# Key-packing matmuls read the loaded fp32 adjacency rows directly through a bf16 view; ACT keeps only the neighbour count, and the load, count and pack handshakes are rearranged

A Trainium2 kernel in raw Bass, reviewed for correctness before it was run.

## The reference

~~~python
import numpy as np
import jax
import jax.numpy as jnp
def _softmax(x, axis=-1):
    return jax.nn.softmax(x, axis=axis)
def _gelu(x):
    return jax.nn.gelu(x, approximate=True)
def _silu(x):
    return jax.nn.silu(x)
def _sigmoid(x):
    return jax.nn.sigmoid(x)
def _layernorm(x, axis=-1, eps=1e-05):
    m = jnp.mean(x, axis=axis, keepdims=True)
    v = jnp.var(x, axis=axis, keepdims=True)
    return (x - m) / jnp.sqrt(v + eps)
def _scatter_add(tgt, idx, src, axis=0):
    return tgt.at[idx].add(src)
def _segment_sum(src, seg, n):
    return jax.ops.segment_sum(src, seg, n)
kernel_name = 'mk_adj_preln_d2_adj_r2_505a44'
def setup_inputs(seed: int=0):
    np.random.seed(seed)
    _w = jnp.asarray
    def _rec_inputs():
        import jax
        import jax.numpy as jnp
        _gk = jax.random.key(seed)
        x = -0.0002928 + 1 * jax.random.normal(jax.random.fold_in(_gk, 1), (4096, 256), jnp.float32)
        _a = jax.random.bernoulli(jax.random.fold_in(_gk, 2), 0.000976562, (4096, 4096))
        _af = _a.astype(jnp.float32)
        adj = _af
        return (x, adj)
    x, adj = _rec_inputs()
    def _L0_gnn_setup():
        import jax, jax.numpy as jnp
        import numpy as np
        N = 4096
        D_IN = 256
        D_OUT = 256
        NEG_BIG = -9000000000000000.0
        key = jax.random.key(seed)
        kx, ka, kw, kb, kn, ke = jax.random.split(key, 6)
        x = jax.random.normal(kx, (N, D_IN), dtype=jnp.float32)
        adj = (jax.random.uniform(ka, (N, N)) > 0.9).astype(jnp.float32)
        stdv = 1.0 / np.sqrt(D_OUT)
        weight = jax.random.uniform(kw, (D_IN, D_OUT), minval=-stdv, maxval=stdv, dtype=jnp.float32)
        bias = jax.random.uniform(kb, (D_OUT,), minval=-stdv, maxval=stdv, dtype=jnp.float32)
        node_w = jax.random.uniform(kn, (D_IN, 1), minval=-1.0, maxval=1.0, dtype=jnp.float32)
        stdv_e = 1.0 / np.sqrt(D_IN)
        edge_w = jax.random.uniform(ke, (D_IN, D_IN), minval=-stdv_e, maxval=stdv_e, dtype=jnp.float32)
        return {'x': x, 'adj': adj, 'weight': weight, 'bias': bias, 'node_w': node_w, 'edge_w': edge_w}
    _L0_gnn_all = _L0_gnn_setup()
    _L0_gnn_in = {k: v for k, v in _L0_gnn_all.items() if k in ('weight', 'bias', 'node_w', 'edge_w')}
    del _L0_gnn_all
    def _L1_gnn_setup():
        import jax, jax.numpy as jnp
        import numpy as np
        KAPPA = -1.0
        EPS = 1e-10
        N, D_IN, D_OUT = (4096, 256, 256)
        def _artan_k(x):
            sc = np.sqrt(-KAPPA)
            return jnp.arctanh(jnp.clip(sc * x, -1.0 + 1e-07, 1.0 - 1e-07)) / sc
        def _tan_k(x):
            sc = np.sqrt(-KAPPA)
            return jnp.tanh(sc * x) / sc
        def _clamp_abs(x, eps=EPS):
            return jnp.where(x >= 0, 1.0, -1.0) * jnp.maximum(jnp.abs(x), eps)
        def _norm(x):
            return jnp.sqrt(jnp.maximum(jnp.sum(x * x, axis=-1, keepdims=True), EPS * EPS))
        def mobius_matvec(W, x):
            x_norm = _norm(x)
            mx = x @ W
            mx_norm = _norm(mx)
            res = _tan_k(mx_norm / x_norm * _artan_k(x_norm)) * (mx / mx_norm)
            return jnp.where(mx_norm <= EPS, 0.0, res)
        def mobius_scalar_mul(r, x):
            x_norm = _norm(x)
            return _tan_k(r * _artan_k(x_norm)) * (x / x_norm)
        def weighted_midpoint_lincomb(A, X):
            gamma = jnp.maximum(2.0 / (1.0 + KAPPA * jnp.sum(X * X, axis=-1, keepdims=True)), 1e-15)
            denom = _clamp_abs(A @ (gamma - 1.0))
            nom = A @ (gamma * X)
            two_mean = nom / denom
            sq = jnp.sum(two_mean * two_mean, axis=-1, keepdims=True)
            a_mean = two_mean / (1.0 + jnp.sqrt(jnp.maximum(1.0 + KAPPA * sq, EPS)))
            alpha = jnp.sum(A, axis=-1, keepdims=True)
            return mobius_scalar_mul(alpha, a_mean)
        def logmap0(x):
            xn = _norm(x)
            return _artan_k(xn) * x / xn
        def expmap0(u):
            un = _norm(u)
            return _tan_k(un) * u / un
        key = jax.random.key(seed)
        k1, k2, k3 = jax.random.split(key, 3)
        X = jax.random.normal(k1, (N, D_IN), dtype=jnp.float32) * 0.001
        A_hat = jax.random.uniform(k2, (N, N), dtype=jnp.float32) / N
        W = jax.random.normal(k3, (D_IN, D_OUT), dtype=jnp.float32) * 0.01
        return {'X': X, 'A_hat': A_hat, 'W': W}
    _L1_gnn_all = _L1_gnn_setup()
    _L1_gnn_in = {k: v for k, v in _L1_gnn_all.items() if k in ('W',)}
    del _L1_gnn_all
    return {'x': x, 'adj': adj, 'L0_gnn_weight': _L0_gnn_in['weight'], 'L0_gnn_bias': _L0_gnn_in['bias'], 'L0_gnn_node_w': _L0_gnn_in['node_w'], 'L0_gnn_edge_w': _L0_gnn_in['edge_w'], 'L1_gnn_W': _L1_gnn_in['W']}
def reference(x, adj, L0_gnn_weight, L0_gnn_bias, L0_gnn_node_w, L0_gnn_edge_w, L1_gnn_W):
    import jax
    import jax.numpy as jnp
    def _L0_gnn_ref(x, adj, weight, bias, node_w, edge_w):
        import jax, jax.numpy as jnp
        import numpy as np
        N = 4096
        D_IN = 256
        D_OUT = 256
        NEG_BIG = -9000000000000000.0
        node_att = jax.nn.softmax(x @ node_w, axis=0)
        h = x @ edge_w
        e = h @ h.T
        e = jnp.where(adj > 0, e, NEG_BIG)
        edge_att = jax.nn.softmax(e, axis=1)
        combined_att = node_att * edge_att
        support = x @ weight
        output = adj * combined_att @ support
        return output + bias
    def _L1_gnn_ref(X, A_hat, W):
        import jax, jax.numpy as jnp
        import numpy as np
        KAPPA = -1.0
        EPS = 1e-10
        N, D_IN, D_OUT = (4096, 256, 256)
        def _artan_k(x):
            sc = np.sqrt(-KAPPA)
            return jnp.arctanh(jnp.clip(sc * x, -1.0 + 1e-07, 1.0 - 1e-07)) / sc
        def _tan_k(x):
            sc = np.sqrt(-KAPPA)
            return jnp.tanh(sc * x) / sc
        def _clamp_abs(x, eps=EPS):
            return jnp.where(x >= 0, 1.0, -1.0) * jnp.maximum(jnp.abs(x), eps)
        def _norm(x):
            return jnp.sqrt(jnp.maximum(jnp.sum(x * x, axis=-1, keepdims=True), EPS * EPS))
        def mobius_matvec(W, x):
            x_norm = _norm(x)
            mx = x @ W
            mx_norm = _norm(mx)
            res = _tan_k(mx_norm / x_norm * _artan_k(x_norm)) * (mx / mx_norm)
            return jnp.where(mx_norm <= EPS, 0.0, res)
        def mobius_scalar_mul(r, x):
            x_norm = _norm(x)
            return _tan_k(r * _artan_k(x_norm)) * (x / x_norm)
        def weighted_midpoint_lincomb(A, X):
            gamma = jnp.maximum(2.0 / (1.0 + KAPPA * jnp.sum(X * X, axis=-1, keepdims=True)), 1e-15)
            denom = _clamp_abs(A @ (gamma - 1.0))
            nom = A @ (gamma * X)
            two_mean = nom / denom
            sq = jnp.sum(two_mean * two_mean, axis=-1, keepdims=True)
            a_mean = two_mean / (1.0 + jnp.sqrt(jnp.maximum(1.0 + KAPPA * sq, EPS)))
            alpha = jnp.sum(A, axis=-1, keepdims=True)
            return mobius_scalar_mul(alpha, a_mean)
        def logmap0(x):
            xn = _norm(x)
            return _artan_k(xn) * x / xn
        def expmap0(u):
            un = _norm(u)
            return _tan_k(un) * u / un
        XW = mobius_matvec(W, X)
        AXW = weighted_midpoint_lincomb(A_hat, XW)
        return expmap0(jax.nn.relu(logmap0(AXW)))
    h = jnp.maximum(_layernorm(x, axis=-1), 0.0)
    x = x + _L0_gnn_ref(h, adj, L0_gnn_weight, L0_gnn_bias, L0_gnn_node_w, L0_gnn_edge_w)
    h = jnp.maximum(_layernorm(x, axis=-1), 0.0)
    x = x + _L1_gnn_ref(h, adj, L1_gnn_W)
    return x
_drawn_inputs = setup_inputs
def setup_inputs(seed=0):
    import zlib
    import numpy as np
    out = dict(_drawn_inputs(seed))
    spreads = {}
    factors = {'L0_gnn_weight': 8.0, 'L0_gnn_node_w': 8.0, 'L0_gnn_edge_w': 8.0}
    for name, (base, spread) in spreads.items():
        noise = np.random.default_rng([zlib.crc32(name.encode()), seed]).standard_normal(out[name].shape)
        drawn = base * np.exp(spread * noise) if base else spread * noise
        out[name] = jnp.asarray(drawn.astype(out[name].dtype))
    for name, factor in factors.items():
        out[name] = (out[name] * factor).astype(out[name].dtype)
    return out
~~~

## The kernel before

This version passed the check below.

Parts that the change does not touch are left out, as marked.

~~~python
import math
from contextlib import ExitStack
import concourse.bass as bass
from concourse import mybir
P = 128
ALU = mybir.AluOpType
ACT = mybir.ActivationFunctionType
F32 = mybir.dt.float32
BF16 = mybir.dt.bfloat16
F16 = mybir.dt.float16
I32 = mybir.dt.int32
AX = mybir.AxisListType.X
RMAX = bass.bass_isa.ReduceOp.max
RADD = bass.bass_isa.ReduceOp.add
LN_EPS = 1e-5
EPS = 1e-10
CLIP = 1.0 - 1e-7
CLIP32 = 1.0 - 2.0 ** -23
ATCLIP = 0.5 * math.log((1.0 + CLIP32) / (1.0 - CLIP32))
NEG_BIG = -9000000000000000.0
GB = 4
SLOTS = 16
BPW = 3
TILES = 5
def gnn_program(nc, x, adj, weight, bias, node_w, edge_w, W1, out):
    N, D = x.shape
    NB = N // P
    NG = NB // GB
    assert NG % 2 == 0 and NG >= 4
    KD = D // P
    DY = D + 1
    DYP = DY + 3
    CH = 512
    NCH = N // CH
    WORK = 30240
    P0_AT = 23500
    KEY = 256
    BITS = N // KEY
    UNITS = 2
    UW = N // UNITS
    GT = GB * TILES
    EW = TILES * P
    EXP = 127 + 8
    MASK = -(1 << 23)
    TPC = CH // P
    table_h = nc.dram_tensor("table_h", [N, D], F32, kind="Internal").ap()
    table_y = nc.dram_tensor("table_y", [N, DYP], F32, kind="Internal").ap()
    rows = lambda t: t.rearrange("(b p) d -> p b d", p=P)
    x_r, out_r, th_r, ty_r = rows(x), rows(out), rows(table_h), rows(table_y)
    with ExitStack() as ctx:
        def sb(name, shape, dt=F32):
            return ctx.enter_context(nc.sbuf_tensor(name, shape, dt))
        def sem(name):
            return ctx.enter_context(nc.semaphore(name))
        bank = [ctx.enter_context(nc.psum_tensor(f"bank{i}", [P, CH], F32)) for i in range(8)]
# ... lines 56 to 61 left out
        GXW = 3 * D // 2
# ... lines 63 to 81 left out
        work = sb("work", [P, WORK])
        def arena(off, *shape, dt=F32):
            n = 1
            for s in shape:
                n *= s
            words = n if dt == F32 else (n + 1) // 2
            v = work[:, off:off + words]
            if dt != F32:
                v = v.bitcast(dt)
            if len(shape) == 2:
                v = v.rearrange("p (a b) -> p a b", a=shape[0])
# ... lines 93 to 200 left out
        MEAN, VAR, STD, RSTD, NMR = (cs(k) for k in range(15, 20))
        BATCHES = ((0, 1, 2, 3), (4, 5, 6), (7,))
# ... lines 203 to 284 left out
        A = {n: sem("ga_" + n) for n in (
            "hn", "staged", "stage_free", "setT", "setTc", "adj", "x", "done", "gT", "gTc", "scores",
            "masked", "max", "exp", "weights", "pt", "ptc", "agg", "aggc", "aggT", "aggTc", "proj")}
        def ga_sp(e):
            e.dma_start(hn, th_r).then_inc(A["hn"], 16)
            with e.Fori(0, NB) as i:
                e.wait_ge(A["done"], i + 1)
                e.dma_start(ad, adj[bass.ds(i * P, P), :]).then_inc(A["adj"], 16)
                e.dma_start(xr, x[bass.ds(i * P, P), :]).then_inc(A["x"], 16)
            e.wait_ge(A["done"], NB + 1)
        def ga_dve(d):
# ... lines 296 to 302 left out
            with d.Fori(0, NB) as i:
                d.wait_ge(A["adj"], 16 * (i + 1))
                d.tensor_scalar(em, ad, 0.0, NEG_BIG, ALU.is_le, ALU.mult)
                d.drain()
                for c in range(NCH):
                    d.wait_ge(A["scores"], NCH * i + c + 1)
                    d.tensor_tensor(em[:, c * CH:(c + 1) * CH], em[:, c * CH:(c + 1) * CH],
                                    bank[c % 2][:, :], ALU.add).then_inc(A["masked"], 1)
                d.drain()
                d.tensor_reduce(sc[:, 0:1], em, AX, ALU.max)
                d.drain()
                d.tensor_scalar(sc[:, 1:2], sc[:, 0:1], -1.0, None, ALU.mult)
                d.drain().then_inc(A["max"], 1)
                d.wait_ge(A["exp"], i + 1)
                d.tensor_tensor(em, em, ad, ALU.mult)
                d.drain().then_inc(A["weights"], 1)
                d.reciprocal(sc[:, 3:4], sc[:, 2:3])
                d.wait_ge(A["x"], 16 * (i + 1))
                d.tensor_tensor(xr, xr, bias_bc[:, :], ALU.add)
                d.drain()
                d.tensor_tensor(sc[:, 4:5], sc[:, 3:4], natt[:, bass.ds(i, 1)], ALU.mult)
                d.drain()
                d.wait_ge(A["proj"], i + 1)
                d.scalar_tensor_tensor(x1[:, bass.ds(i, 1), :], bank[7][:, 0:D], sc[:, 4:5], xr, ALU.mult, ALU.add)
                d.drain().then_inc(A["done"], 1)
        def ga_pe(t):
            t.sem_inc(A["stage_free"], 1)
            with t.Fori(0, NB) as i:
                t.wait_ge(A["staged"], i + 1)
                t.wait_ge(A["setTc"], i + 1)
                for c in range(KD):
                    last = t.transpose(bank[2][:, c * P:(c + 1) * P], stg[:, c * P:(c + 1) * P], ident[:, :])
                t.drain().then_inc(A["stage_free"], 1)
                t.sem_inc(A["setT"], 1)
            t.wait_ge(A["setTc"], NB + 1)
            with t.Fori(0, NB) as i:
                for r in range(KD):
                    for c in range(KD):
                        last = t.matmul(bank[2][:, r * P:(r + 1) * P], rhs_g[:, c, r * P:(r + 1) * P],
                                        hnT[:, c, bass.ds(i * P, P)], start=(c == 0), stop=(c == KD - 1))
                last.then_inc(A["gT"], 1)
                t.wait_ge(A["gTc"], i + 1)
                for c in range(NCH):
                    t.wait_ge(A["masked"], NCH * i + c + 1)
                    for k in range(KD):
                        last = t.matmul(bank[c % 2][:, :], gT[:, k, :], hnT[:, k, c * CH:(c + 1) * CH],
                                        start=(k == 0), stop=(k == KD - 1))
                    last.then_inc(A["scores"], 1)
                t.wait_ge(A["weights"], i + 1)
                def add_chunk(c):
                    t.wait_ge(A["ptc"], NCH * i + c + 1)
                    for q in range(TPC):
                        n = c * TPC + q
                        last = t.matmul(bank[5][:, 0:D], pt[:, c % 2, q * P:(q + 1) * P], hn[:, n, :],
                                        start=(n == 0), stop=(n == NB - 1))
                    return last
                for c in range(NCH):
                    for q in range(TPC):
                        n = c * TPC + q
                        last = t.transpose(bank[3 + c % 2][:, q * P:(q + 1) * P], em[:, n * P:(n + 1) * P],
                                           ident[:, :])
                    last.then_inc(A["pt"], 1)
                    if c:
                        add_chunk(c - 1)
                add_chunk(NCH - 1).then_inc(A["agg"], 1)
                t.wait_ge(A["aggc"], i + 1)
                for k in range(KD):
                    last = t.transpose(bank[6][:, k * P:(k + 1) * P], ag[:, k * P:(k + 1) * P], ident[:, :])
                last.then_inc(A["aggT"], 1)
                t.wait_ge(A["aggTc"], i + 1)
                for k in range(KD):
                    last = t.matmul(bank[7][:, 0:D], agT[:, k, :], w0[:, k, :], start=(k == 0), stop=(k == KD - 1))
                last.then_inc(A["proj"], 1)
        def ga_act(a):
            a.sem_inc(A["setTc"], 1)
            with a.Fori(0, NB) as t:
                a.wait_ge(A["setT"], t + 1)
                for c in range(KD):
                    a.activation(hnT[:, c, bass.ds(t * P, P)], bank[2][:, c * P:(c + 1) * P], ACT.Copy)
                a.drain().then_inc(A["setTc"], 1)
            with a.Fori(0, NB) as i:
                a.wait_ge(A["gT"], i + 1)
                a.activation(gT.rearrange("p a b -> p (a b)"), bank[2][:, 0:D], ACT.Copy).then_inc(A["gTc"], 1)
                a.wait_ge(A["max"], i + 1)
                a.activation(em, em, ACT.Exp, bias=sc[:, 1:2], accum_out=sc[:, 2:3]).then_inc(A["exp"], 1)
                for c in range(NCH):
                    a.wait_ge(A["pt"], NCH * i + c + 1)
                    a.activation(pt[:, c % 2, :], bank[3 + c % 2][:, :], ACT.Copy).then_inc(A["ptc"], 1)
                a.wait_ge(A["agg"], i + 1)
                a.activation(ag, bank[5][:, 0:D], ACT.Copy).then_inc(A["aggc"], 1)
                a.wait_ge(A["aggT"], i + 1)
                a.activation(agT.rearrange("p a b -> p (a b)"), bank[6][:, 0:D], ACT.Copy).then_inc(A["aggTc"], 1)
        adu, o = arena(0, 2, UNITS, UW)
        abf, o = arena(o, UNITS, UW, dt=BF16)
        gat, o = arena(o, 2 * GT, D)
        gat = gat.rearrange("p (k n) d -> p k n d", k=2)
        wid, o = arena(o, BITS, P, dt=BF16)
        idb, o = arena(o, P, dt=BF16)
        iokb, o = arena(o, KEY, dt=BF16)
        upper, o = arena(o, P, dt=BF16)
        iow, o = arena(o, EW, dt=F16)
        iok, o = arena(o, KEY)
        posc, o = arena(o, TILES)
        t16, o = arena(o, 2, GB, SLOTS)
        ia, o = arena(o, GB, SLOTS)
        ib, o = arena(o, GB, SLOTS)
        wf, o = arena(o, GB, SLOTS)
        cf, o = arena(o, GB, SLOTS)
        tp, o = arena(o, GB, SLOTS)
        r1, o = arena(o, GB, SLOTS)
        e48, o = arena(o, GB, BPW * SLOTS)
        s16, o = arena(o, GB, SLOTS)
        nv, o = arena(o, 2, GB)
        nvb, o = arena(o, GB, dt=BF16)
        cnt, o = arena(o, 2, GB, UNITS)
        ends, o = arena(o, 2, GB)
        vt, o = arena(o, GB, 2 * SLOTS + 2, dt=F16)
        oh, o = arena(o, 2 * GT, SLOTS)
        oh = oh.rearrange("p (k n) s -> p k n s", k=2)
        rr, o = arena(o, GT)
        jt, o = arena(o, GT, SLOTS)
        jj, o = arena(o, GT)
        ixf, o = arena(o, 2, GT)
        ee, o = arena(o, 2, GT)
        es, o = arena(o, GB, SLOTS)
        sm, o = arena(o, 6, GB)
        pr, o = arena(o, GB, SLOTS)
        e3, o = arena(o, GT, 4, dt=BF16)
        m3, o = arena(o, GB, 4, dt=BF16)
        pe_, o = arena(o, GT)
        ot, o = arena(o, GT, P, dt=BF16)
        otp, o = arena(o, GT, P)
        am1, o = arena(o, GB, EW, dt=BF16)
        assert o <= WORK, o
        xr2 = xs
        flat = front[:, :, :].rearrange("p a n -> p (a n)")
        am = flat[:, 2 * GB * D:2 * GB * D + GB * EW].bitcast(BF16).rearrange("p (k b e) -> p k b e", k=2, b=GB)
        spare = flat[:, 2 * GB * D + GB * EW:]
        assert KEY == D
        key = fs[:, 0:2, :]
        aT = spare[:, 2 * KEY:2 * KEY + 2 * D].rearrange("p (k c n) -> p k c n", k=2, c=KD)
        low = spare[:, 2 * KEY + 2 * D:].bitcast(BF16)
        oe = low[:, 0:GT * 3 * SLOTS].rearrange("p (n q s) -> p n q s", q=3, s=SLOTS)
        zeros = low[:, GT * 3 * SLOTS:GT * 3 * SLOTS + GB * SLOTS]
        junk = fs[:, :, :]
        idx = sb("idx", [P, NB * TILES], I32)
        first_e = sb("first_e", [P, NB])
        last_e = sb("last_e", [P, NB])
        bad = sb("bad", [P, NB])
        badc = sb("badc", [P, 2])
        ddum = sb("ddum", [P, 1])
        tab = sb("tab", [P, 1])
        flag = sb("flag", [P, 1], I32)
        t6b = bank[6][:, :].bitcast(BF16)
        L = {n: sem("fa_" + n) for n in (
            "conv",
            "pack",
            "key",
            "nv",
            "start",
            "m",
            "v",
            "idx",
            "x",
            "xb",
            "ott",
            "otc",
            "exp_g",
            "dot",
            "ohe",
            "es",
            "smax",
            "m3",
            "pexp",
            "mx",
            "den",
            "less",
            "otp",
            "otp_act",
            "agg",
            "aggc",
            "proj",
            "x1",
            "flag1")}
        L["adj"] = [sem(f"fa_adj{n}") for n in range(2)]
        L["gat"] = [[sem(f"fa_gat{k}{b}") for b in range(GB)] for k in range(2)]
        def fast_constants(p):
            p.iota(iow, pattern=[[1, EW]], base=0, channel_multiplier=0, allow_small_or_imprecise_dtypes=True)
            p.iota(iok, pattern=[[1, KEY]], base=0, channel_multiplier=0, allow_small_or_imprecise_dtypes=True)
            p.drain()
            p.iota(posc, pattern=[[P, TILES]], base=0, channel_multiplier=1, allow_small_or_imprecise_dtypes=True)
            p.memset(wid, 0.0)
            p.tensor_copy(idb, ident[:, :])
            p.tensor_copy(iokb, iok)
            p.memset(upper, 1.0)
            p.memset(bad[:, :], 0.0)
            p.drain()
            for m in range(BITS):
                p.affine_select(out=wid[:, m, :], in_=wid[:, m, :], compare_op=ALU.not_equal, fill=float(KEY << m),
                                base=0, pattern=[[-1, P]], channel_multiplier=1)
            p.affine_select(out=upper, in_=upper, compare_op=ALU.is_gt, fill=0.0, base=0, pattern=[[1, P]],
                            channel_multiplier=-1)
            p.drain().then_inc(s_const, 1)
        def load_block(e, n, k):
            if isinstance(n, int) and n < 2:
                rows_n = adj[n * P:(n + 1) * P, :]
            else:
                e.wait_ge(L["conv"], UNITS * (n - 1))
                rows_n = adj[bass.ds(n * P, P), :]
            e.dma_start(adu[:, k, :, :].rearrange("p h n -> p (h n)"), rows_n).then_inc(L["adj"][k], 16)
        EARLY = GB + 2
        def fast_load(e):
            with e.Fori(0, (NB - EARLY) // 2) as j:
                for n in range(2):
                    load_block(e, 2 * j + EARLY + n, n)
        def unit_conv(a, g, k, u):
            b, h = u // UNITS, u % UNITS
            a.wait_ge(L["adj"][b % 2], 16 * (2 * g + b // 2 + 1))
            a.wait_ge(L["pack"], UNITS * GB * g + UNITS * b + h + 1)
            a.activation(abf[:, h, :], adu[:, b % 2, h, :], ACT.Copy,
                         accum_out=cnt[:, k, b, h:h + 1]).then_inc(L["conv"], 1)
        def early_act(a):
            def beside(n):
                if 1 <= n <= UNITS * GB:
                    unit_conv(a, 0, 0, n - 1)
                if n == NG + 2:
                    unit_conv(a, 1, 1, 0)
                    unit_conv(a, 1, 1, 1)
            return beside
        def fast_act(a):
            a.sem_inc(L["otc"], 1)
            def body(wd, ls, at_, ag_):
                def conv(u, group):
                    if group:
                        g, k = group
                        if u == 0 and not (isinstance(g, int) and g < 2):
                            a.wait_ge(L["nv"], g - 1)
                        unit_conv(a, g, k, u)
                ahead = (wd[0] + 1, 1 - wd[1]) if wd and not (isinstance(wd[0], int) and wd[0] + 1 >= NG) else None
                def ott(b):
                    if at_:
                        g, k = at_
                        if b == 0:
                            a.wait_ge(L["otp"], g + 1)
                        a.wait_ge(L["ott"], GB * g + b + 1)
                        a.activation(ot[:, b * TILES:(b + 1) * TILES, :],
                                     t6b[:, 0:EW].rearrange("p (q n) -> p q n", q=TILES),
                                     ACT.Copy).then_inc(L["otc"], 1)
                def aggregate(b):
                    if ag_:
                        g, k = ag_
                        a.wait_ge(L["agg"], GB * g + b + 2 * GB + 1)
                        a.wait_ge(L["proj"], GB * g + b + 1)
                        a.activation(aT[:, b % 2, :, :].rearrange("p c n -> p (c n)"), bank[4 + b % 2][:, 0:D],
                                     ACT.Copy).then_inc(L["aggc"], 1)
                if ls and not at_:
                    a.wait_ge(s_negmax, 1)
                    a.activation(natt[:, :], logit[:, :], ACT.Exp, bias=cs(1)[:, 1:2], accum_out=cs(0)[:, 2:3])
                    a.drain().then_inc(s_exp, 1)
                n = ag_[0] + 3 if ag_ and isinstance(ag_[0], int) else 0
                if n == NG + 2:
                    norm_root(a, bf.front, 1)
                for b in (0, 1):
                    ott(2 * b)
                    ott(2 * b + 1)
                    if n == NG + 2:
                        norm_rows(a, bf.front, 4 + b)
                    aggregate(b)
                if n == NG + 1:
                    norm_root(a, bf.front, 0)
                    for done in BATCHES[0]:
                        norm_rows(a, bf.front, done)
                    a.activation(tab[:, :], eps_t[:, :], ACT.Exp)
                if n == NG + 2:
                    norm_rows(a, bf.front, 6)
                for u in range(2, UNITS * GB):
                    conv(u, wd)
                for b in (2, 3):
                    aggregate(b)
                if at_:
                    g, k = at_
                    a.wait_ge(L["smax"], g + 1)
                    for b in range(GB):
                        a.activation(pr[:, b, :], es[:, b, :], ACT.Exp, bias=sm[:, 1, b:b + 1],
                                     accum_out=sm[:, 2, b:b + 1])
                    a.drain().then_inc(L["den"], 1)
                conv(0, ahead)
                conv(1, ahead)
                if at_:
                    a.wait_ge(L["less"], g + 1)
                    a.activation(pe_, ee[:, 1, :], ACT.Exp).then_inc(L["pexp"], 1)
                    a.wait_ge(L["agg"], GB * g + 2 * GB)
                    a.wait_ge(L["pexp"], g + 1)
                    for n in range(BY_DVE, GT):
                        last = a.activation(otp[:, n, :], ot[:, n, :], ACT.Copy, scale=pe_[:, n:n + 1])
                    last.then_inc(L["otp_act"], 1)
            staged(a, body, 1)
        def fast_pool(p):
            def body(wd, ls, at_, ag_):
                if ls:
                    g, k = ls
                    p.wait_ge(L["agg"], GB * g + 2)
                    p.wait_ge(L["idx"], g + 1)
                    p.sem_inc(s_go, 1)
                    for n in range(GT):
                        if n == GT // 2:
                            p.wait_ge(L["agg"], GB * g + GB)
                            p.sem_inc(s_go, 1)
                        p.indirect_dma_start(gat[:, k, n, :], None, table_h,
                                             bass.IndirectOffsetOnAxis(ix[:, k, n:n + 1], 0)) \
                            .then_inc(L["gat"][k][n // TILES], 16)
                    p.wait_ge(L["x1"], GB * g + GB)
                    p.dma_start(xr2[:, k, :, :], x_r[:, grp(g), :]).then_inc(L["x"], 16)
                    p.wait_ge(L["x"], 16 * (g + 1))
                    for b in range(GB):
                        p.tensor_tensor(xr2[:, k, b, :], xr2[:, k, b, :], bias_bc[:, :], ALU.add)
                    p.drain().then_inc(L["xb"], 1)
            staged(p, body, 1)
        ix = ixf.bitcast(I32)
        def fast_flag(p):
            p.wait_ge(L["flag1"], 1)
            p.partition_all_reduce(badc[:, 1:2], badc[:, 0:1], P, RMAX)
            p.drain()
            p.tensor_copy(flag[:, :], badc[:, 1:2])
            p.drain().then_inc(s_flag, 1)
        def general_path(eng, *parts):
            eng.wait_ge(s_flag, 1)
            f = eng.value_load(flag[0:1, 0:1], min_val=0, max_val=1)
            with eng.If(f > 0):
                for part in parts:
                    barrier(eng)
                    if part:
                        part(eng)
                eng.nop()
            with eng.Else():
                eng.nop()
        BY_DVE = GT - 10
        EB = (3, 4, 5)
        def unit_pack(t, g, u, banks):
            b, h = u // UNITS, u % UNITS
            into = bank[banks[b % 2]]
            if h == 0:
                t.wait_ge(L["key"], GB * g + b + 1)
                t.matmul(into[:, 0:KEY], idb, iokb, start=True, stop=False)
            t.wait_ge(L["conv"], UNITS * GB * g + UNITS * b + h + 1)
            for m in range(BITS // UNITS):
                mm = h * BITS // UNITS + m
                last = t.matmul(into[:, 0:KEY], wid[:, mm, :], abf[:, h, m * KEY:(m + 1) * KEY],
                                start=False, stop=(mm == BITS - 1))
            last.then_inc(L["pack"], 1)
        def early_pe(t):
            t.wait_ge(s_const, 1)
            t.sem_inc(L["pack"], UNITS)
            def beside(n):
                if 2 <= n <= UNITS * GB + 1:
                    unit_pack(t, 0, n - 2, (6, 7))
            return beside
        def fast_pe(t):
            t.sem_inc(L["agg"], 2 * GB)
            t.sem_inc(L["proj"], 2)
            def body(wd, ls, at_, ag_):
                def pack(u):
                    if wd:
                        unit_pack(t, wd[0], u, (0, 1))
                def proj(b):
                    if not ag_:
                        return
                    g, k = ag_
                    t.wait_ge(L["aggc"], GB * g + b + 1)
                    if b == 0:
                        t.wait_ge(L["x1"], GB * g + 2 * GB)
                    if b == 2 and at_:
                        t.wait_ge(L["otc"], GB * at_[0] + GB + 1)
                    for c in range(KD):
                        last = t.matmul(bank[7 - b // 2][:, b % 2 * D:(b % 2 + 1) * D], aT[:, b % 2, c, :], w0[:, c, :],
                                        start=(c == 0), stop=(c == KD - 1))
                    last.then_inc(L["proj"], 1)
                def ott(b):
                    if at_:
                        g, k = at_
                        if b == 0 and not ag_:
                            t.wait_ge(s_restfree, NG + 2)
                        if b == 0:
                            t.wait_ge(L["x1"], GB * g + GB)
                        t.wait_ge(L["otc"], GB * g + b + 1)
                        for q in range(TILES):
                            last = t.transpose(t6b[:, q * P:(q + 1) * P], am[:, k, b, q * P:(q + 1) * P], idb)
                        last.then_inc(L["ott"], 1)
                def aggregate(b, c):
                    if ag_:
                        g, k = ag_
                        if b == 0:
                            t.wait_ge(L["otp"], g + 2)
                        if (b + 1) * TILES > BY_DVE:
                            t.wait_ge(L["otp_act"], g + 1)
                        if b == 2 and at_:
                            t.wait_ge(L["dot"], GT // 2 * at_[0] + GT // 2)
                        elif b >= 2:
                            t.wait_ge(L["aggc"], GB * g + b - 1)
                        for q in range(TILES):
                            n = b * TILES + q
                            last = t.matmul(bank[4 + b % 2][:, c * P:(c + 1) * P],
                                            gat[:, k, n, c * P:(c + 1) * P], otp[:, n, :],
                                            start=(q == 0), stop=(q == TILES - 1))
                        if c == KD - 1:
                            last.then_inc(L["agg"], 1)
                if ls:
                    t.wait_ge(L["nv"], ls[0] + 1)
                    t.matmul(bank[2][:, 0:GB], upper, nvb, start=True, stop=True).then_inc(L["start"], 1)
                if ag_ and not (isinstance(ag_[0], int) and ag_[0] == 0):
                    t.wait_ge(L["aggc"], GB * ag_[0])
                for b in range(GB):
                    ott(b)
                    if b < GB - 1:
                        aggregate(b // 2, b % 2)
                if not at_:
                    pack(0)
                    pack(1)
                if ls:
                    g, k = ls
                    for b in range(GB):
                        t.wait_ge(L["m"], GB * g + b + 1)
                        for q in range(TILES):
                            last = t.matmul(bank[2 + b // 2][:, ((b % 2) * TILES + q) * 33:
                                                             ((b % 2) * TILES + q) * 33 + 33],
                                            am[:, k, b, q * P:(q + 1) * P], vt[:, b, 0:33], start=True, stop=True)
                        if b % 2:
                            last.then_inc(L["v"], 1)
                aggregate(1, 1)
                proj(0)
                if at_:
                    pack(0)
                proj(1)
                if at_:
                    pack(1)
                if at_ and ag_:
                    t.wait_ge(L["aggc"], GB * ag_[0] + 2)
                def exp_g(first, last_):
# ... lines 741 to 755 left out
                exp_g(0, GT // 4)
                pack(2)
                pack(3)
                exp_g(GT // 4, GT // 4 + 2)
                pack(4)
                pack(5)
                exp_g(GT // 4 + 2, GT // 2)
                pack(6)
                pack(7)
                if at_:
                    g, k = at_
# ... lines 767 to 791 left out
        def keys(d, g, k, pair, banks):
            bs = (2 * pair, 2 * pair + 1)
            d.wait_ge(L["pack"], UNITS * GB * g + UNITS * (2 * pair + 2) + UNITS)
            d.tensor_copy(ddum[:, :], eps_t[:, :])
            for b in bs:
                d.max(t16[:, k, b, 0:8], bank[banks[b % 2]][:, 0:KEY])
            d.drain()
            for b in bs:
                d.match_replace(key[:, b % 2, :], t16[:, k, b, 0:8], bank[banks[b % 2]][:, 0:KEY], -1.0) \
                    .then_inc(L["key"], 1)
            d.drain()
# ... lines 803 to 819 left out
        def edge_list(d, g, k, at_):
# ... lines 821 to 825 left out
                if at_:
                    d.tensor_reduce(sm[:, 0, :], es, AX, ALU.max)
                then(d, d.tensor_scalar(ti, ti, KEY - 1, None, ALU.bitwise_and))
                if at_:
                    d.tensor_scalar(sm[:, 1, :], sm[:, 0, :], -1.0, None, ALU.mult)
# ... lines 831 to 858 left out
                d.drain()
                d.tensor_scalar(wf, s16, float(KEY), None, ALU.is_ge)
                d.tensor_scalar(tw, s16.bitcast(I32), 23, None, ALU.logical_shift_right)
                d.tensor_reduce(alpha[:, grp(g)], cnt[:, k, :, :], AX, ALU.add)
                then(d, d.tensor_copy(ti, s16))
                d.tensor_reduce(nv[:, k, :], wf, AX, ALU.add)
                then(d, d.tensor_scalar(ti, ti, KEY - 1, None, ALU.bitwise_and))
                d.tensor_copy(nvb, nv[:, k, :])
                d.drain().then_inc(L["nv"], 1)
# ... lines 868 to 871 left out
        def fast_dve(d):
# ... lines 873 to 877 left out
            def edges(g, k):
# ... lines 879 to 899 left out
                for v in range(2):
                    half = slice(v * GT // 2, (v + 1) * GT // 2)
                    sel = bank[2 + v][:, 0:33 * GT // 2].rearrange("p (n s) -> p n s", s=33)
                    d.scalar_tensor_tensor(jt[:, half, :], sel[:, :, 0:SLOTS], float(KEY), jt[:, half, :], ALU.mult,
                                           ALU.add)
                then(d, d.tensor_tensor(oh[:, k, :, :], bc(iok[:, 0:SLOTS], [P, GT, SLOTS], 1),
# ... lines 906 to 1128 left out
        M = {n: sem("gm_" + n) for n in ("y", "adj", "adj_used", "t", "tc", "nom", "nomc", "alpha")}
        def gm_sp(e):
            e.dma_start(yr, ty_r).then_inc(M["y"], 16)
            with e.Fori(0, NB) as i:
                e.wait_ge(M["t"], NCH * (i + 1))
                e.wait_ge(M["alpha"], i + 1)
                e.dma_start(ad2, adj[bass.ds(i * P, P), :]).then_inc(M["adj"], 16)
        def gm_pe(t):
            t.sem_inc(M["t"], NCH)
            t.wait_ge(M["y"], 16)
            with t.Fori(0, NB) as i:
                t.wait_ge(M["adj"], 16 * (i + 1))
                t.wait_ge(M["nomc"], i + 1)
                def add_chunk(c):
# ... lines 1143 to 1157 left out
        def gm_act(a):
            a.sem_inc(M["nomc"], 1)
            with a.Fori(0, NB) as i:
                for c in range(NCH):
                    a.wait_ge(M["t"], NCH * (i + 1) + c + 1)
                    a.activation(at2[:, c % 2, :], bank[3 + c % 2][:, :], ACT.Copy).then_inc(M["tc"], 1)
                a.wait_ge(M["nom"], i + 1)
                a.activation(nom[:, bass.ds(i, 1), :], bank[5][:, 0:DY], ACT.Copy)
                a.drain().then_inc(M["nomc"], 1)
        def gm_dve(d):
            d.sem_inc(M["alpha"], 1)
            with d.Fori(0, NB) as i:
                d.wait_ge(M["adj"], 16 * (i + 1))
                d.tensor_reduce(alpha[:, bass.ds(i, 1)], ad2, AX, ALU.add).then_inc(M["alpha"], 1)
            d.wait_ge(M["nomc"], NB + 1)
# ... lines 1173 to 1183 left out
        otf = otf.rearrange("p (k q) n -> p k q n", k=2)
        iow2, o = arena(o, EW, dt=F16)
        idb2, o = arena(o, P, dt=BF16)
        mm2, o = arena(o, 2, EW, dt=BF16)
        mm1, o = arena(o, EW, dt=BF16)
        se2, o = arena(o, 2, 2 * GB)
        assert o <= WORK, o
        F = {n: sem("fm_" + n) for n in (
# ... lines 1192 to 1258 left out
        def fm_act(a):
            a.sem_inc(F["tc"], 2)
            a.sem_inc(F["nomc"], 2)
            with a.Fori(0, NG // 2) as j:
                for k in (0, 1):
                    g = 2 * j + k
                    for b in range(GB):
                        a.wait_ge(F["t"], GB * g + b + 3)
                        a.wait_ge(F["nom"], GB * g + 2 * GB + b - 1)
                        a.activation(otf[:, b % 2, :, :],
                                     bank[6 + b % 2][:, :].bitcast(BF16)[:, 0:EW].rearrange("p (q n) -> p q n", q=TILES),
                                     ACT.Copy).then_inc(F["tc"], 1)
                        a.wait_ge(F["nom"], GB * g + 2 * GB + b + 1)
                        a.activation(nom[:, at(g * GB + b), :], bank[4 + b % 2][:, 0:DY], ACT.Copy)
                        a.drain().then_inc(F["nomc"], 1)
        S0, DN, RD, WW, NN, TA, FF, S5, F3, U1, U2, U3 = (cs(k) for k in range(12))
# ... lines 1275 to 1331 left out
        def second_act(a, B):
            f = B.front
            for g in range(NG):
                a.wait_ge(B.sq1, g + 1)
                for b in range(GB):
                    n = g * GB + b
                    a.wait_ge(f.prod, n + 1)
                    a.activation(mx[:, n, :], bank[2 + b][:, 0:D], ACT.Copy)
                    a.activation(hs[:, g % 2, b, :], bank[2 + b][:, 0:D], ACT.Square, accum_out=S2[:, n:n + 1])
                a.drain().then_inc(f.prod_used, 1)
# ... lines 1342 to 1350 left out
            for g in range(0, NG, 2):
                for b in range(GB):
                    n = g * GB + b
                    a.activation(ys[:, g, b, 0:D], mx[:, n, :], ACT.Copy, scale=GR[:, n:n + 1])
                a.activation(ys[:, g, :, D], GM1[:, g * GB:g * GB + GB], ACT.Copy)
                a.drain().then_inc(B.ys[0], 1)
        def out_act(a, B):
# ... lines 1358 to 1499 left out
        def _(a):
            a.sem_inc(f0.x_used, 2)
            a.wait_ge(s_ident, 1)
            def first(st, nm, tr, pd):
                def hi(b):
                    if pd:
                        g, k = pd
                        a.wait_ge(f0.prod, GB * (g + 2) + b + 1)
                        a.activation(gx_b[:, at(g * GB + b), 0:D], bank[2 + b][:, 0:D], ACT.Copy).then_inc(s_hi, 1)
                hi(0)
                if nm:
# ... lines 1511 to 1520 left out
                if pd:
                    g, k = pd
                    for b in (0, 1):
                        a.wait_ge(s_rest, GB * g + b + 1)
                        a.activation(gx_b[:, at(g * GB + b), D:2 * D], res[:, k, b, :], ACT.Copy)
                    a.drain().then_inc(s_mid, 1)
            staged(a, first, rolled=False, beside=early_act(a))
# ... lines 1528 to 1601 left out
_INS = ['x', 'adj', 'L0_gnn_weight', 'L0_gnn_bias', 'L0_gnn_node_w', 'L0_gnn_edge_w', 'L1_gnn_W']
def kernel(**inputs):
# ... lines 1604 to 1608 left out
    for name in _INS:
        a = np.ascontiguousarray(inputs[name])
        arrays[f"in_{name}"] = a
        args.append(nc.dram_tensor(f"in_{name}", a.shape, mybir.dt.from_np(a.dtype), kind="ExternalInput").ap())
    out = nc.dram_tensor("out_0", inputs['x'].shape, F32, kind="ExternalOutput").ap()
# ... lines 1614 to 1616 left out
~~~

## The change

The adjacency holds only 0.0 and 1.0, so the upper 16 bits of each fp32 word are already the exact bf16 value. The pack matmuls therefore stream `upper_half`, a stride-2 bf16 view of `adu`, and no longer wait for ACT to convert each half row. ACT's pass remains only for the row sums in `cnt`, with its main output going to a scratch tile `counted`. The loader now also waits for `pack` before it overwrites a buffer, because PE has become a reader of `adu`.

~~~diff
--- before.py
+++ after.py
@@ -392,9 +392,11 @@
                 a.activation(ag, bank[5][:, 0:D], ACT.Copy).then_inc(A["aggc"], 1)
                 a.wait_ge(A["aggT"], i + 1)
                 a.activation(agT.rearrange("p a b -> p (a b)"), bank[6][:, 0:D], ACT.Copy).then_inc(A["aggTc"], 1)
         adu, o = arena(0, 2, UNITS, UW)
-        abf, o = arena(o, UNITS, UW, dt=BF16)
+        upper_half = adu.rearrange("p k h n -> p (k h n)").bitcast(BF16).rearrange(
+            "p (k h n c) -> p k h n c", k=2, h=UNITS, c=2)[:, :, :, :, 1]
+        counted, o = arena(o, UNITS, UW, dt=BF16)
         gat, o = arena(o, 2 * GT, D)
         gat = gat.rearrange("p (k n) d -> p k n d", k=2)
         wid, o = arena(o, BITS, P, dt=BF16)
         idb, o = arena(o, P, dt=BF16)
@@ -507,8 +509,9 @@
             if isinstance(n, int) and n < 2:
                 rows_n = adj[n * P:(n + 1) * P, :]
             else:
                 e.wait_ge(L["conv"], UNITS * (n - 1))
+                e.wait_ge(L["pack"], UNITS * n)
                 rows_n = adj[bass.ds(n * P, P), :]
             e.dma_start(adu[:, k, :, :].rearrange("p h n -> p (h n)"), rows_n).then_inc(L["adj"][k], 16)
         EARLY = GB + 2
         def fast_load(e):
@@ -517,10 +520,9 @@
                     load_block(e, 2 * j + EARLY + n, n)
         def unit_conv(a, g, k, u):
             b, h = u // UNITS, u % UNITS
             a.wait_ge(L["adj"][b % 2], 16 * (2 * g + b // 2 + 1))
-            a.wait_ge(L["pack"], UNITS * GB * g + UNITS * b + h + 1)
-            a.activation(abf[:, h, :], adu[:, b % 2, h, :], ACT.Copy,
+            a.activation(counted[:, h, :], adu[:, b % 2, h, :], ACT.Copy,
                          accum_out=cnt[:, k, b, h:h + 1]).then_inc(L["conv"], 1)
         def early_act(a):
             def beside(n):
                 if 1 <= n <= UNITS * GB:
@@ -643,12 +645,14 @@
             into = bank[banks[b % 2]]
             if h == 0:
                 t.wait_ge(L["key"], GB * g + b + 1)
                 t.matmul(into[:, 0:KEY], idb, iokb, start=True, stop=False)
-            t.wait_ge(L["conv"], UNITS * GB * g + UNITS * b + h + 1)
+            if h == 0:
+                t.wait_ge(L["adj"][b % 2], 16 * (2 * g + b // 2 + 1))
             for m in range(BITS // UNITS):
                 mm = h * BITS // UNITS + m
-                last = t.matmul(into[:, 0:KEY], wid[:, mm, :], abf[:, h, m * KEY:(m + 1) * KEY],
+                last = t.matmul(into[:, 0:KEY], wid[:, mm, :],
+                                upper_half[:, b % 2, h, m * KEY:(m + 1) * KEY],
                                 start=False, stop=(mm == BITS - 1))
             last.then_inc(L["pack"], 1)
         def early_pe(t):
             t.wait_ge(s_const, 1)
~~~

## The check

The check is the build for the chip, then a run in the instruction-level simulator with its race detector on. The run must end, and the outputs must be finite and agree with the reference within bounds. The ways it can end:

A. it passes
B. a data race: two accesses to the same memory (SBUF, PSUM or DRAM) that nothing orders, a PSUM bank conflict among them
C. a semaphore race: a wait that different increments can meet, or an increment or clear that is not ordered with a wait and can change what the wait sees
D. deadlock or hang: instructions wait on each other for ever, whether the build finds the cycle, the simulator stops, or the run times out
E. NaN or inf turns up in an output or on the way
F. wrong values: finite, but they differ from the reference by more than the check allows
G. a read of memory that was never written or still holds another tile's data, or an access out of bounds
H. the build refuses the kernel: no space, an operand or instruction that the hardware rules do not allow, or a check of the builder such as low-precision accumulation
I. the chip stops the program with an error

## The review, before the run

**View and numerics.** `adu` is 2 x 2 x 2048 fp32, which is 8192 words or 16384 bf16 elements. With `c=2`, index 1 is the high half on a little-endian layout: 1.0 is 0x3F80 and 0.0 is 0. The moving operand is `[128, 256]` with step 2 at a 2-byte offset. The Trainium skill's SBUF page asks only for element-size alignment, so this is legal. Weights reach 256<<15 = 2^23 and `iokb` adds at most 255, so fp32 accumulation stays exact. `counted` has the old `abf` size, so no arena offset moves.

**adu, DMA against PE.** `pack` starts at 2 through `t.sem_inc(L["pack"], UNITS)`. Block n-2 is packed when it reaches 2 + 2(n-1) = 2n, and the loader waits `UNITS * n`. This is exact.

**adu, DMA against ACT.** `e.wait_ge(L["conv"], UNITS * (n - 1))` still covers block n-2. Safe.

**adu, PE after DMA.** Block 4g+b is load number 2g + b//2 + 1 in its buffer. The wait is 16 times that, on a semaphore per buffer. One DMA brings both halves, so waiting only at `h == 0` is enough.

**Key banks.** The `key` wait before `start=True` and the DVE wait on `pack` are unchanged. Safe.

**Early loads.** Block 4 now needs `pack` at 8 and block 5 needs 10, reached at PE stages 7 and 9. If SP issued something that PE needs behind those waits, it would hang. The old conv wait already pulled SP to ACT stages 6 and 8, and PE trails by about one stage. The SP code is not shown, so a small risk remains.

**counted.** Nobody reads it. Units u and u+2 write the same half. The order used to come from ACT to PE to ACT through `conv` and `pack`; now it is only ACT program order, with no drain among units 2 to 7. This is dubious under a strict detector.

**cnt, ACT against DVE: the least trusted place.** ACT writes `accum_out=cnt[:, k, b, h:h + 1]`. DVE reads all four blocks in `d.tensor_reduce(alpha[:, grp(g)], cnt[:, k, :, :], AX, ALU.add)`. The visible DVE code waits only on `pack`, in `keys`. Formerly that was enough by transitivity: PE waited `conv` for each unit before its matmuls, so `pack` implied that the count had landed. The change deletes that PE wait and adds no `conv` wait on DVE.

What remains goes through the loader. Packing block 4g+3 needs its DMA, which waited `conv >= UNITS * (4g+2)`, so only blocks up to 4g+1 are known to be counted. The counts for b = 2 and 3 (units 4 to 7) are unordered with the reduction.

Take g = 1. DVE passes `keys` for pair 1 at `pack >= 8 + 8 + 2 = 18`. PE can get there with `conv` guaranteed only to 12, while ACT owes increments 13 to 16. In this step `at_` is empty, so no `den` or `pexp` exchange ties ACT to DVE. The visible ACT signal `s_exp` comes before `conv(2..7)` in ACT's order, so it covers none of them. The `nv` wait in `conv` protects only the reverse direction, where the slot is reused two groups later.

Each ACT pass over 2048 elements costs roughly 2 µs, while eight 256-column matmuls are quicker, so PE really can run ahead of ACT. If DVE read first, `alpha` would take unwritten or old counts. If ACT happens to finish first, the values are right, but the pair is still unordered for the race detector. A `conv` wait in the omitted DVE lines would close this, and the old code had no need of one.

Chances: A 8%, B 77%, C 1%, D 6%, E 2%, F 2%, G 2%, H 2%, I 0%.

Forecast: B

## The result

The version failed with a data race.

~~~text
RaceCondition: Single-core race (core 0)
WRITE(work) without proper synchronization with prior op WRITE(work) which is Activation instruction #100, but this WRITE is only synchronized with Activation instructions through #99.
Prior Instruction I-1821 : ACT Activation wait:S[fa_adj1]>=48 out=[dt.bfloat16@work_set+16384:[[60480, 128], [1, 2048]], dt.float32@work_set+23129:[[30240, 128], [1, 1]]] in=[dt.float32@work_set+4096:[[30240, 128], [1, 2048]], 0, 1, 0] func=ActivationFunctionType.Copy  update:S[fa_conv]++1
Current Instruction I-1825 : ACT Activation wait:S[fa_adj0]>=64 out=[dt.bfloat16@work_set+16384:[[60480, 128], [1, 2048]], dt.float32@work_set+23131:[[30240, 128], [1, 1]]] in=[dt.float32@work_set:[[30240, 128], [1, 2048]], 0, 1, 0] func=ActivationFunctionType.Copy  update:S[fa_conv]++1
~~~

## The repair

A later version passed the same check. Against the failing version:

~~~diff
--- before.py
+++ after.py
@@ -515,18 +515,21 @@
             e.dma_start(adu[:, k, :, :].rearrange("p h n -> p (h n)"), rows_n).then_inc(L["adj"][k], 16)
         EARLY = GB + 2
         def fast_load(e):
             with e.Fori(0, (NB - EARLY) // 2) as j:
                 for n in range(2):
                     load_block(e, 2 * j + EARLY + n, n)
         def unit_conv(a, g, k, u):
             b, h = u // UNITS, u % UNITS
             a.wait_ge(L["adj"][b % 2], 16 * (2 * g + b // 2 + 1))
+            before = UNITS * GB * g + u - 1
+            if not isinstance(g, int) or before > 0:
+                a.wait_ge(L["conv"], before)
             a.activation(counted[:, h, :], adu[:, b % 2, h, :], ACT.Copy,
                          accum_out=cnt[:, k, b, h:h + 1]).then_inc(L["conv"], 1)
         def early_act(a):
             def beside(n):
                 if 1 <= n <= UNITS * GB:
                     unit_conv(a, 0, 0, n - 1)
                 if n == NG + 2:
                     unit_conv(a, 1, 1, 0)
                     unit_conv(a, 1, 1, 1)
@@ -857,18 +860,19 @@
                 d.drain()
                 for b in range(GB):
                     d.match_replace(e48[:, b, :], s16[:, b, 0:8], e48[:, b, :], -1.0)
                 d.drain()
                 for b in range(GB):
                     d.max(s16[:, b, 8:16], e48[:, b, :])
                 d.drain()
                 d.tensor_scalar(wf, s16, float(KEY), None, ALU.is_ge)
                 d.tensor_scalar(tw, s16.bitcast(I32), 23, None, ALU.logical_shift_right)
+                d.wait_ge(L["conv"], UNITS * GB * (g + 1))
                 d.tensor_reduce(alpha[:, grp(g)], cnt[:, k, :, :], AX, ALU.add)
                 then(d, d.tensor_copy(ti, s16))
                 d.tensor_reduce(nv[:, k, :], wf, AX, ALU.add)
                 then(d, d.tensor_scalar(ti, ti, KEY - 1, None, ALU.bitwise_and))
                 d.tensor_copy(nvb, nv[:, k, :])
                 d.drain().then_inc(L["nv"], 1)
                 d.tensor_tensor(sm[:, 5, :], alpha[:, grp(g)], nv[:, k, :], ALU.not_equal)
                 d.tensor_scalar(vt[:, :, 0:SLOTS], tw, EXP, None, ALU.subtract)
                 d.tensor_copy(vt[:, :, SLOTS:2 * SLOTS], ti)
~~~

## Which parts matter

Each of these was run through the same check:

- only the part of the repair at lines 524 to 524 (from `a.activation(counted[:, h, :], adu[:, b % 2, h, :], ACT.Copy,`) of the failing version: failed with a data race ("RaceCondition: Single-core race (core 0) / READ(work) without proper synchronization with prior op WRITE(work) which is Activation instruction #102, but this READ is only synchronized with Activation instructions through #101. / Prior Instruction I-1836 : ACT Activation wait:S[fa_conv]>=11 out=[dt.bfloat16@work_set+16384:[[60480, 128], [1, 2048]], dt.float32@work_set+23131:[[30240, 128], [1, 1]]] in=[dt.float32@work_set:[[30240, 128], [1, 2048]], 0, 1, 0] func=ActivationFunctionType.Copy  update:S[fa_conv]++1")
- only the part of the repair at lines 866 to 866 (from `d.tensor_reduce(alpha[:, grp(g)], cnt[:, k, :, :], AX, ALU.add)`) of the failing version: failed with a data race, as before

## Why

**What the tool stopped on.** Both instructions in the message are ACT passes of `unit_conv`.

The prior one waits `fa_adj1>=48`. The wait value is `16 * (2 * g + b // 2 + 1)`, and its input at word 4096 is `adu[:, 1, 0, :]`, so b is odd and h = 0. That gives g = 1, b = 1, u = 2.

The current one waits `fa_adj0>=64` and reads word 0, so g = 1, b = 2, h = 0, u = 4. Their `accum_out` words, 23129 and 23131, are different elements of `cnt`.

What they share is the main output. Both write bf16 element 16384, which is `counted[:, 0, :]` (`adu` is 8192 words, or 16384 bf16 elements). It is a write after a write on one half of the scratch tile.

**Why nothing orders them.** The old `unit_conv` waited `UNITS * GB * g + UNITS * b + h + 1` on `pack`. For u = 4 that is 8 + 4 + 1 = 13. `pack` starts at 2, so 13 means eleven units packed. The eleventh is g = 1, u = 2, and PE had waited `conv` for it. ACT was thus ordered behind its own earlier write through PE.

The change removes both links: the `pack` wait in `unit_conv` and the `conv` wait in `unit_pack`. The wait left for u = 4 is on the load of block 6. That load waited `UNITS * (n - 1)` = 10 on `conv`, which reaches only u = 1. `for u in range(2, UNITS * GB): conv(u, wd)` has no drain between its passes, and ACT program order alone does not satisfy the detector.

**A second race behind it.** One of the two deletions, that of the `conv` wait in `unit_pack`, also unorders `cnt`. With only the ACT part of the repair, the check failed on a READ against the pass that waits `fa_conv>=11` and writes word 23131, again g = 1, u = 4, numbered #102 there. The read was synchronised through #101.

The load of block 7 waited `conv` for 12, and the twelfth increment is u = 3, which matches. The message as printed here does not show the reader. The DVE reduction `d.tensor_reduce(alpha[:, grp(g)], cnt[:, k, :, :], AX, ALU.add)` fits, because the repair's remaining part sits directly before it and clears the failure.

**The repair.** Both parts are needed; each alone still failed with a data race.

- In `unit_conv`, `a.wait_ge(L["conv"], before)` waits 8g + u - 1. For g = 1, u = 4 that is 11, the increment of u = 2. Nothing reads `counted`, so this satisfies the check on dead data rather than protecting a value.
- `d.wait_ge(L["conv"], UNITS * GB * (g + 1))` makes DVE wait for all eight counts of the group. This cures a true race between engines.

The `before > 0` test only skips the waits of group 0's first two units, which have no predecessor.

**Not settled.** The evidence does not show fully why group 0's units, spread over the early stages, drew no complaint. Whether giving each unit its own scratch region could replace the ACT wait was not run.

## On a chip

The reported overwrite of `counted` should do no harm, since no code reads that tile and the Trainium skill's TensorE page says ACT runs as a strict FIFO. The `cnt` race behind it could do harm: the engines run independently, so DVE could sum counts that ACT has not yet written and put a wrong row sum in `alpha`. That rests on the code and the partial run; no chip run is shown, and the outcome would depend on timing and on what the kernel does after it compares `alpha` with `nv`, which is not shown.

## The review in hindsight

The forecast of B was right. The deciding step was asking what `pack` still implied once PE no longer waited on `conv`. The count "`conv` guaranteed only to 12" agrees with the run of the ACT part alone, where u = 4 is #102 and the read was synchronised through #101, which the numbering makes u = 3.

Distrusting `cnt` was sound; the gap was in `counted`. The tool stopped first on `counted`, which the review gave a few sentences and called "dubious under a strict detector". It had the needed facts: units u and u+2 share a half, and there is "no drain among units 2 to 7". It did not do the count that would have shown the lost ordering. For g = 1, u = 4, the load it waits on reaches `conv` 10, while u = 2 is increment 11. The old `pack` wait of 13 minus the initial 2 gave that 11.

## What to carry to other kernels

When a wait is removed because its stated dependency is gone, list everything else it ordered through other engines: here the pair of waits also ordered ACT against its own earlier write, and PE's `conv` wait also ordered DVE behind the counts. For each remaining pair, compute the semaphore value still guaranteed and compare it with the increment needed. A scratch output that nobody reads still needs ordered writes to pass this race detector, and issue order on one engine was not enough. After finding one race, check the others that the same deletion opens, since the tool's message here named one pair, and the other race appeared once that pair was ordered.
